# A change to a kernel

A Trainium2 kernel in raw Bass. Each change is traced through the code before it is run; then its result is given, and at the end why.

## The kernel

This version passes the check below. Parts that the changes do not touch are left out, as marked.

~~~python
import math
from contextlib import ExitStack
import concourse.bass as bass
from concourse import mybir
F32 = mybir.dt.float32
F32R = mybir.dt.float32r
I32 = mybir.dt.int32
ALU = mybir.AluOpType
ACT = mybir.ActivationFunctionType
AX_X = mybir.AxisListType.X
ds = bass.ds
P = 128
# ... lines 13 to 18 left out
class At:
    def __init__(self, loop, off, unroll):
        self.loop, self.off, self.unroll = loop, off, unroll
# ... lines 22 to 26 left out
    def turn(self, ring):
        assert self.unroll % ring == 0
        return self.off // ring if self.loop is None else self.loop * (self.unroll // ring) + self.off // ring
    def slot(self, ring):
        assert self.unroll % ring == 0
        return self.off % ring
    def within(self, count):
        return self.loop is not None or 0 <= self.off < count
    def reuses(self, ring):
        return self.loop is not None or self.off >= ring
def hold(eng, passed):
    eng.sem_inc(passed, 1)
def run_steps(eng, first, count, unroll, head, tail, step):
    loops = max(0, (count - tail - head) // unroll)
    if loops < 2:
        loops = 0
    for n in range(first, head):
        step(At(None, n, unroll))
    if loops:
        with eng.Fori(0, loops) as i:
            for r in range(unroll):
                step(At(i, head + r, unroll))
    for n in range(head + loops * unroll, count):
        step(At(None, n, unroll))
# ... lines 51 to 53 left out
):
    L, D = x.shape
    F = W1T.shape[1]
    E = TW1T.shape[0]
    N = 32
    Q = P // N
    G = D // Q
    CH = L // P
    KD = D // P
    FT = F // P
    BG = P // Q
    NBATCH = G // BG
    TB = 4
    BT = TB * P
    NBLK = CH // TB
    POW = 8
    scratch = lambda name, shape: nc.dram_tensor(name, shape, F32, kind="Internal").ap()
    powers_d = scratch("powers_d", (G, P, 2, P))
    kernel_d = scratch("kernel_d", (D, 2 * P))
# ... lines 73 to 78 stand in the diff
            ps = lambda name, shape: ctx.enter_context(nc.psum_tensor(name, shape, F32))
            sem = lambda name: ctx.enter_context(nc.semaphore(name))
            return sb, ps, sem
        sb, _, _ = tensors(whole)
        ident = sb("ident", [P, P])
        minus_half = sb("minus_half", [P, 1])
        def three_pass(out_, pairs, lhs, rhs, free=None):
            last = None
            for k in range(pairs):
                lh, ll = lhs(k)
                rh, rl = rhs(k)
                for m, (a, b) in enumerate(((lh, rh), (lh, rl), (ll, rh))):
                    last = nc.tensor.matmul(out_, a, b, start=(k == 0 and m == 0),
                                            stop=(k == pairs - 1 and m == 2))
            return last
        with ExitStack() as conv:
            sb, _, _ = tensors(conv)
# ... lines 96 to 102 left out
            with ExitStack() as ctx:
                sb, ps, sem = tensors(ctx)
# ... lines 105 to 184 left out
                    def _(sp):
                        sp.dma_start(w_stage, in_WT.rearrange("(k p) h -> p k h", p=P)).then_inc(w_loaded, 16)
                        def load(s):
                            if s.reuses(4):
                                sp.wait_ge(xn_ready, s.n - 3)
                            sp.dma_start(x_t[:, s.slot(4), :], x_rev[ds(s.n, 1)].rearrange("a p d -> (a p) d")
                                         ).then_inc(x_loaded[s.slot(4)], 16)
                        run_steps(sp, 0, CH, 4, 4, 4, load)
# ... lines 193 to 412 left out
                        def step(s):
                            c = s + 3
                            if c.within(CH):
                                pool.wait_ge(var_ready, c.n + 1)
                                i = c.slot(4)
                                nc.gpsimd.tensor_tensor(rstd[:, i], var[:, i], minus_half[:, :],
                                                        ALU.pow).then_inc(rstd_ready, 1)
# ... lines 420 to 430 left out
            with ExitStack() as ctx:
# ... lines 432 to 466 left out
                XN = CH * Q
# ... lines 468 to 474 left out
                with nc.Block() as block:
# ... lines 476 to 497 left out
                        def turn(g, local, b):
                            r = g.slot(4)
                            pe.wait_ge(pg_loaded[r], 16 * load_of(g, "in", b).turn(4) + 16)
                            pe.wait_ge(v_ready, g.n + 1)
                            for m in range(2):
                                last = nc.tensor.transpose(vp[:, g.slot(2), m * P:(m + 1) * P], pg[:, r, m], ident[:, :])
                            last.then_inc(v_turned, 1)
                            for m in range(2):
                                last = nc.tensor.matmul(kp[:, ds(local * Q, Q)], pg[:, r, m],
                                                        tap_weights[:, m, ds(g.n, 1), :].rearrange("p a q -> p (a q)"),
                                                        start=(m == 0), stop=(m == 1), skip_group_check=True)
                            last.then_inc(pg_used, 1)
# ... lines 510 to 607 left out
                    def _(dve):
# ... lines 609 to 611 left out
                        for kind, b in ORDER:
# ... lines 613 to 633 left out
                            def scale(n):
# ... lines 635 to 639 left out
                            def step(c):
                                first = c.loop is None and c.off == 0
# ... lines 642 to 649 left out
                                nc.vector.tensor_tensor(scan_a[:, :, :], scan_a[:, :, :], scan_b[:, :, :],
                                                        ALU.add).then_inc(scan_sum, 1)
# ... lines 652 to 654 left out
                                nc.vector.tensor_tensor(state(n + 1), state(n + 1), scan_a[:, :, :],
                                                        ALU.add).then_inc(scan_sum, 1)
# ... lines 657 to 661 left out
                    def _(pool):
# ... lines 663 to 668 left out
                        for kind, b in ORDER:
                            if kind == "out":
# ... lines 671 to 673 left out
                                with pool.Fori(0, BG // 4) as i:
                                    for r in range(4):
                                        g = group(i, r, b)
                                        pool.wait_ge(y_ready, g.n + 3)
                                        hold(pool, b_passed["pool"])
                                        nc.gpsimd.tensor_tensor(
                                            carry[:, g.slot(2), :, 1:CH, :],
                                            states[:, b % XR, 0:CH - 1, :, ds(i * 4 + r, 1)]
                                            .rearrange("p c m a -> p m (c a)").unsqueeze(3).to_broadcast([P, 2, CH - 1, Q]),
# ... lines 683 to 689 stand in the diff
            out_bias = sb("out_bias", [P, D])
            y_t, xc = sb("y_t", [P, 2, TB, D]), sb("xc", [P, 2, TB, D])
            g_f = sb("g_f", [P, 2, BT])
            g_hi, g_lo = sb("g_hi", [P, 2, KD, BT], F32R), sb("g_lo", [P, 2, KD, BT], F32R)
            th, za_b, v_f = sb("th", [P, 2, BT]), sb("za_b", [P, 2, BT]), sb("v_f", [P, 2, BT])
            v_hi, v_lo = sb("v_hi", [P, 2, KD, BT], F32R), sb("v_lo", [P, 2, KD, BT], F32R)
# ... lines 696 to 710 left out
            stat, aggr, var_c, root = ([sem(f"{n}_{w}") for w in ("x", "r", "x1")] for n in ("stat", "aggr", "var", "root"))
# ... lines 712 to 720 left out
            with nc.Block() as block:
                @block.sync
                def _(sp):
# ... lines 724 to 753 left out
                def _(pe):
                    def step(m):
                        if m.loop is None and m.off == 0:
                            pe.wait_ge(wstep, 4)
                        if m.within(CH):
# ... lines 759 to 763 left out
                            for half in range(2):
                                cols = slice(half * D + o * P, half * D + (o + 1) * P)
                                last = three_pass(zp[:, m.slot(2), half], KD,
# ... lines 767 to 930 left out
                def _(pool):
# ... lines 932 to 936 left out
                    def step(m):
                        a = m + (-5)
                        if a.within(CH):
                            bs, j = of_block(a)
                            pool.wait_ge(rn_ready, a.n + 1)
                            if a.reuses(8) and j == 0:
                                pool.wait_ge(x1_saved[bs], 16 * a.turn(8))
                            nc.gpsimd.tensor_tensor(x1_t[:, bs, j], rn[:, a.slot(2)], xc[:, bs, j],
                                                    ALU.add).then_inc(x1_ready, 1)
# ... lines 946 to 949 left out
                        if a.within(CH):
# ... lines 951 to 953 left out
                            nc.gpsimd.tensor_tensor(xnb[:, a.slot(2)], xn_c[:, a.slot(2)], out_bias[:, :],
                                                    ALU.add).then_inc(xnb_ready, 1)
                            root_of(1, a)
                        a = m + (-5)
                        if a.within(CH):
# ... lines 959 to 964 stand in the diff
            m2_hi, m2_lo = sb("m2_hi", [P, FT, D], F32R), sb("m2_lo", [P, FT, D], F32R)
# ... lines 966 to 971 stand in the diff
                gt_hi, gt_lo = sb("gt_hi", [P, KD, D], F32R), sb("gt_lo", [P, KD, D], F32R)
                gate_bias = sb("gate_bias", [P, KD])
                x2_in = sb("x2_in", [P, 2, KD, BT])
                xg_hi, xg_lo = sb("xg_hi", [P, 2, KD, BT], F32R), sb("xg_lo", [P, 2, KD, BT], F32R)
                relu = sb("relu", [P, BT])
                hp = ps("hp", [P, 4, 512])
# ... lines 978 to 982 left out
                with nc.Block() as block:
                    @block.sync
                    def _(sp):
                        sp.dma_start(gs[:, :, :], gate_w1T.rearrange("(k p) o -> p k o", p=P)).then_inc(gw_loaded, 16)
                        sp.dma_start(gate_bias[:, :], gate_b1).then_inc(gb_loaded, 16)
                        x2T_b = x2T_d.rearrange("(k p) t -> p k t", p=P)
                        def step(s):
                            if s.reuses(2):
                                sp.wait_ge(xg_lo_ready, s.n - 1)
                            sp.dma_start(x2_in[:, s.slot(2)], x2T_b[:, :, ds(s.n * BT, BT)]
                                         ).then_inc(xg_loaded[s.slot(2)], 16)
                        run_steps(sp, 0, NBLK, 2, 2, 2, step)
                    @block.scalar
                    def _(act):
                        act.wait_ge(gw_loaded, 16)
                        nc.scalar.activation(gt_hi[:, :, :], gs[:, :, :], ACT.Copy).then_inc(gsplit, 1)
                        act.wait_ge(gb_loaded, 16)
                        def step(s):
                            a = s + 1
                            if a.within(NBLK):
                                act.wait_ge(xg_loaded[a.slot(2)], 16 * a.turn(2) + 16)
# ... lines 1004 to 1007 left out
                            if s.within(NBLK):
                                for o in range(KD):
# ... lines 1010 to 1013 left out
                                    nc.scalar.activation(relu[:, :], hp[:, o], ACT.Relu, bias=gate_bias[:, o:o + 1],
                                                         scale=1.0, accum_out=gate_sum[:, o, ds(s.n, 1)]
# ... lines 1016 to 1018 left out
                    def _(dve):
                        dve.wait_ge(gsplit, 1)
                        nc.vector.tensor_tensor(gt_lo[:, :, :], gs[:, :, :], gt_hi[:, :, :].bitcast(F32),
                                                ALU.subtract).then_inc(gsplit, 1)
                        def step(s):
                            dve.wait_ge(xg_hi_ready, s.n + 1)
                            i = s.slot(2)
                            nc.vector.tensor_tensor(xg_lo[:, i], x2_in[:, i], xg_hi[:, i].bitcast(F32),
                                                    ALU.subtract).then_inc(xg_lo_ready, 1)
                        run_steps(dve, 0, NBLK, 2, 2, 2, step)
                    @block.tensor
                    def _(pe):
                        pe.wait_ge(gsplit, 2)
                        def step(s):
                            pe.wait_ge(xg_lo_ready, s.n + 1)
                            for o in range(KD):
                                if s.reuses(1):
                                    pe.wait_ge(h_summed, 4 * (s.n - 1) + o + 1)
                                cols = slice(o * P, (o + 1) * P)
                                three_pass(hp[:, o], KD, lambda k: (gt_hi[:, k, cols], gt_lo[:, k, cols]),
                                           lambda k: (xg_hi[:, s.slot(2), k], xg_lo[:, s.slot(2), k])
                                           ).then_inc(h_ready, 1)
# ... lines 1041 to 1048 stand in the diff
                tb1, tb2 = sb("tb1", [P, E, FT]), sb("tb2", [P, E, D])
                gp = ps("gp", [P, 512])
                small_loaded, g_step, g_prod, g_ready, bias_step = (
                    sem("small_loaded"), sem("g_step"), sem("g_prod"), sem("gate_ready"), sem("bias_step"))
                expert_loaded = [sem(f"expert_loaded{e}") for e in range(E)]
                base_loaded = [sem(f"base_loaded{i}") for i in range(2)]
                mix_step, mix_hi, mix_lo = sem("mix_step"), sem("mix_hi"), sem("mix_lo")
                mix_passed = sem("mix_passed")
# ... lines 1057 to 1084 stand in the diff
                    def _(act):
                        act.dma_start(gw2[:, :, :], gate_w2T.rearrange("(k p) e -> p k e", p=P)).then_inc(small_loaded, 16)
                        act.dma_start(gb2[:, :], gate_b2.partition_broadcast(P)).then_inc(small_loaded, 16)
                        act.dma_start(mb1[:, :], b1).then_inc(small_loaded, 16)
                        act.dma_start(mb2[:, :], b2.partition_broadcast(P)).then_inc(small_loaded, 16)
                        act.dma_start(tb1[:, :, :], Tb1T).then_inc(small_loaded, 16)
# ... lines 1091 to 1100 stand in the diff
                        pe.wait_ge(g_step, 3)
                        for k in range(KD):
                            last = nc.tensor.matmul(gp[:, 0:E], g_wide[:, k], gw2[:, k], start=(k == 0), stop=(k == KD - 1))
                        last.then_inc(g_prod, 1)
                    @block.vector
                    def _(dve):
                        dve.sem_inc(mix_step, 2 * E)
# ... lines 1108 to 1115 left out
                        nc.vector.tensor_tensor(gate[:, :], gp[:, 0:E], gb2[:, :], ALU.add).then_inc(g_ready, 1)
                        dve.wait_ge(g_ready, 1)
                        count = 0
                        for e in range(E):
                            for dst, src in ((mb1, tb1), (mb2, tb2)):
                                if count > 1:
                                    dve.wait_ge(bias_step, count - 1)
                                nc.vector.scalar_tensor_tensor(dst[:, :], src[:, e], gate[:, e:e + 1], dst[:, :],
# ... lines 1124 to 1130 stand in the diff
                                    dve.wait_ge(expert_loaded[e], 16 * s.n + 16)
                                    if e:
                                        dve.wait_ge(mix_step, (s.n + 2) * E + e)
                                    nc.vector.scalar_tensor_tensor(mixed[:, r], expert[:, e], gate[:, e:e + 1],
# ... lines 1135 to 1147 stand in the diff
                xf_hi, xf_lo = sb("xf_hi", [P, KD, BT], F32R), sb("xf_lo", [P, KD, BT], F32R)
                h_f = sb("h_f", [P, 2, BT])
                h_hi, h_lo = sb("h_hi", [P, 4, BT], F32R), sb("h_lo", [P, 4, BT], F32R)
                o_t, x1_f, fin = sb("o_t", [P, TB, D]), sb("x1_f", [P, TB, D]), sb("fin", [P, TB, D])
# ... lines 1152 to 1169 stand in the diff
                        x2T_b = x2T_d.rearrange("(k p) t -> p k t", p=P)
                        x1_b = x1_d.rearrange("(b j) p d -> b p j d", j=TB)
                        out_b_ = out.rearrange("(b j p) d -> b p j d", j=TB, p=P)
                        def one(ap, n):
                            return ap[ds(n, 1)].rearrange("a p j d -> (a p) j d")
                        def step(s):
                            b = s + 1
                            if b.within(NBLK):
                                if b.reuses(1):
                                    sp.wait_ge(xf_lo_ready, b.n)
                                sp.dma_start(x2_f[:, :, :], x2T_b[:, :, ds(b.n * BT, BT)]).then_inc(x2f_loaded, 16)
                            b = s + (-1)
                            if s.within(NBLK):
# ... lines 1183 to 1188 stand in the diff
                        run_steps(sp, -1, NBLK + 1, 1, 2, 2, step)
                        sp.wait_ge(fin_saved, 16 * NBLK)
                    @block.tensor
                    def _(pe):
                        def inner(m):
                            if not m.within(NM):
                                return
                            b, f = block_of(m)
                            if f == 0:
# ... lines 1198 to 1204 stand in the diff
                            if not m.within(NM):
                                return
                            b, f = block_of(m)
# ... lines 1208 to 1223 stand in the diff
                                inner(m)
                                outer(m + (-LAG))
                        tiles(pe, step)
                    @block.scalar
                    def _(act):
# ... lines 1229 to 1235 stand in the diff
                                split(0, True)
                                return
                            if not m.within(NM):
                                return
                            b, f = block_of(m)
                            act.wait_ge(h1_ready, m.n + 1)
# ... lines 1242 to 1253 stand in the diff
                    def _(dve):
                        def split(b):
                            dve.wait_ge(xf_hi_ready, b + 1)
                            nc.vector.tensor_tensor(xf_lo[:, :, :], x2_f[:, :, :], xf_hi[:, :, :].bitcast(F32),
                                                    ALU.subtract).then_inc(xf_lo_ready, 1)
                        def step(m):
# ... lines 1260 to 1262 left out
                            b, f = block_of(m)
                            if m.within(NM):
                                dve.wait_ge(h_hi_ready, m.n + 1)
                                if m.reuses(4):
                                    dve.wait_ge(mm2_done, m.n - 3)
# ... lines 1268 to 1283 stand in the diff
                                nc.vector.bn_stats(stf[:, j], o_t[:, j]).then_inc(statf, 1)
                                dve.wait_ge(statf, c * TB + j + 1)
                                hold(dve, f_held)
                                nc.vector.bn_aggr(mvf[:, j], stf[:, j]).then_inc(aggrf, 1)
                                dve.wait_ge(aggrf, c * TB + j + 1)
                                nc.vector.tensor_scalar(varf[:, j], mvf[:, j, 1:2], EPS, None, ALU.add).then_inc(var_f, 1)
                            j -= 1
                            if 0 <= j < TB:
                                dve.wait_ge(root_f, c * TB + j + 1)
# ... lines 1293 to 1296 left out
                    def _(pool):
                        def step(s):
                            pool.wait_ge(x1f_loaded, 16 * s.n + 16)
                            if s.reuses(1):
                                pool.wait_ge(fin_saved, 16 * s.n)
                            for j in range(TB):
                                pool.wait_ge(var_f, s.n * TB + j + 1)
                                nc.gpsimd.tensor_tensor(rstdf[:, j], varf[:, j], minus_half[:, :],
                                                        ALU.pow).then_inc(root_f, 1)
                                pool.wait_ge(norm_f, s.n * TB + j + 1)
                                nc.gpsimd.tensor_tensor(fin[:, j], o_t[:, j], x1_f[:, j], ALU.add).then_inc(fin_ready, 1)
                        pool.sem_inc(fin_ready, TB)
                        run_steps(pool, 0, NBLK, 1, 2, 2, step)
def laid_out(a):
# ... lines 1311 to 1313 left out
    L, D = x.shape
    E, F, _ = a["L0_ffn_TW1"].shape
    N = a["L0_attn_C"].shape[1]
    Q, G = P // N, D * N // P
# ... lines 1318 to 1359 left out
~~~

## The check

Each version is built for the chip and then run in the instruction-level simulator with its race detector on. The run must end, and the outputs must be finite and agree with the reference within bounds. A version can fail by a data race, a semaphore race, a deadlock, NaN or inf, wrong values, a read of memory that it has not written, or a refusal by the build. The simulator fills memory that was never written with NaN and refuses most reads of bytes that still belong to an earlier tile.

## Change 1, to the kernel above

~~~diff
--- before.py
+++ after.py
@@ -73,6 +73,7 @@
     y_d = scratch("y_d", (CH, P, D))
     x1_d = scratch("x1_d", (CH, P, D))
     x2T_d = scratch("x2T_d", (D, L))
+    part_d = scratch("part_d", (NBLK, P, TB, D))
     with ExitStack() as whole:
         def tensors(ctx):
             sb = lambda name, shape, dt=F32: ctx.enter_context(nc.sbuf_tensor(name, shape, dt))
@@ -683,7 +684,11 @@
                                             head_mask[:, :].unsqueeze(1).unsqueeze(1).to_broadcast([P, 2, CH - 1, Q]),
                                             ALU.mult).then_inc(carry_ready, 1)
         with ExitStack() as ctx:
-            sb, ps, sem = tensors(ctx)
+            sb, ps, _ = tensors(ctx)
+            semaphores = []
+            def sem(name):
+                semaphores.append(nc.alloc_semaphore(name=name))
+                return semaphores[-1]
             gw_hi, gw_lo = sb("gw_hi", [P, KD, 2 * D], F32R), sb("gw_lo", [P, KD, 2 * D], F32R)
             ow_hi, ow_lo = sb("ow_hi", [P, KD, D], F32R), sb("ow_lo", [P, KD, D], F32R)
             glu_bias, half_bias = sb("glu_bias", [P, 2 * KD]), sb("half_bias", [P, KD])
@@ -959,6 +964,8 @@
                             root_of(2, a)
                     pool.wait_ge(bl, 32)
                     quarters(pool, step)
+            nc.clear_and_free_semaphores(semaphores)
+            nc.all_engine_barrier()
         with ExitStack() as ffn:
             sb, _, _ = tensors(ffn)
             m1_hi, m1_lo = sb("m1_hi", [P, KD, F], F32R), sb("m1_lo", [P, KD, F], F32R)
@@ -966,6 +973,18 @@
             mb1, mb2 = sb("mb1", [P, FT]), sb("mb2", [P, D])
             gate_sum = sb("gate_sum", [P, KD, NBLK])
             gate = sb("gate", [P, E])
+            PC = D
+            PARTS = F // PC
+            FT1 = FT // PARTS
+            assert FT1 == KD
+            def piece_of(weight, wide, part, n):
+                if weight == 0:
+                    return wide.rearrange("(k p) (c f) -> c k p f", p=P, f=PC)[part, ds(n, 1)].rearrange("a p f -> (a p) f")
+                return wide.rearrange("(t p) h -> t p h", p=P)[ds(n + part * FT1, 1)].rearrange("a p h -> (a p) h")
+            def place(weight, half, part, n):
+                if weight == 0:
+                    return half[:, ds(n, 1), part * PC:(part + 1) * PC].rearrange("p a f -> p (a f)")
+                return half[:, ds(n + part * FT1, 1), :].rearrange("p a f -> p (a f)")
             with ExitStack() as ctx:
                 sb, ps, sem = tensors(ctx)
                 gs = sb("gs", [P, KD, D])
@@ -1041,8 +1060,7 @@
                         run_steps(pe, 0, NBLK, 2, 2, 2, step)
             with ExitStack() as ctx:
                 sb, ps, sem = tensors(ctx)
-                PC = F // 2
-                PIECES = KD * F // PC
+                PIECES = KD
                 expert, base_w, mixed = sb("expert", [P, E, PC]), sb("base_w", [P, 2, PC]), sb("mixed", [P, 2, PC])
                 g_mean, g_wide = sb("g_mean", [P, KD]), sb("g_wide", [P, KD, P])
                 gw2, gb2 = sb("gw2", [P, KD, E]), sb("gb2", [P, E])
@@ -1057,28 +1075,17 @@
                 def pieces(eng, weight, step):
                     with eng.Fori(0, PIECES // 2) as i:
                         for r in range(2):
-                            step(At(i + weight * (PIECES // 2), r, 2), i, r)
-                def piece_of(weight, wide, i, r):
-                    if weight == 0:
-                        return wide.rearrange("(k p) (r f) -> k r p f", p=P, r=2)[ds(i, 1), r].rearrange("a p f -> (a p) f")
-                    return wide.rearrange("(i r q p) h -> i r p q h", p=P, r=2, q=2)[ds(i, 1), r].rearrange(
-                        "a p q h -> (a p) q h")
-                def to(weight, tile):
-                    return tile if weight == 0 else tile.rearrange("p (q h) -> p q h", q=2)
-                def place(weight, half, i, r):
-                    if weight == 0:
-                        return half[:, ds(i, 1), r * PC:(r + 1) * PC].rearrange("p a f -> p (a f)")
-                    return half[:, ds(i * 4 + 2 * r, 2), :].rearrange("p a f -> p (a f)")
+                            step(At(i + weight * (PIECES // 2), r, 2), i * 2 + r)
                 with nc.Block() as block:
                     @block.sync
                     def _(sp):
                         for weight, (W, TW) in enumerate(((W1T, TW1T), (W2T, TW2T))):
-                            def step(s, i, r):
+                            def step(s, n):
                                 sp.wait_ge(mix_step, s.n * E + 1)
-                                sp.dma_start(to(weight, base_w[:, r]), piece_of(weight, W, i, r)).then_inc(base_loaded[r], 16)
+                                sp.dma_start(base_w[:, s.slot(2)], piece_of(weight, W, 0, n)).then_inc(base_loaded[s.slot(2)], 16)
                                 for e in range(E):
                                     sp.wait_ge(mix_step, (s.n + 1) * E + e + 1)
-                                    sp.dma_start(to(weight, expert[:, e]), piece_of(weight, TW[e], i, r)
+                                    sp.dma_start(expert[:, e], piece_of(weight, TW[e], 0, n)
                                                  ).then_inc(expert_loaded[e], 16)
                             pieces(sp, weight, step)
                     @block.scalar
@@ -1091,10 +1098,10 @@
                         act.dma_start(tb2[:, :, :].rearrange("p e d -> p (e d)"),
                                       Tb2.rearrange("e d -> (e d)").partition_broadcast(P)).then_inc(small_loaded, 16)
                         for weight, hi in enumerate((m1_hi, m2_hi)):
-                            def step(s, i, r):
+                            def step(s, n):
                                 act.wait_ge(mix_step, (s.n + 3) * E)
                                 hold(act, mix_passed)
-                                nc.scalar.activation(place(weight, hi, i, r), mixed[:, r], ACT.Copy).then_inc(mix_hi, 1)
+                                nc.scalar.activation(place(weight, hi, 0, n), mixed[:, s.slot(2)], ACT.Copy).then_inc(mix_hi, 1)
                             pieces(act, weight, step)
                     @block.tensor
                     def _(pe):
@@ -1124,7 +1131,8 @@
                                                                ALU.mult, ALU.add).then_inc(bias_step, 1)
                                 count += 1
                         for weight, (hi, lo) in enumerate(((m1_hi, m1_lo), (m2_hi, m2_lo))):
-                            def step(s, i, r):
+                            def step(s, n):
+                                r = s.slot(2)
                                 dve.wait_ge(base_loaded[r], 16 * s.turn(2) + 16)
                                 dve.wait_ge(mix_lo, s.n + 1)
                                 for e in range(E):
@@ -1135,13 +1143,199 @@
                                                                    base_w[:, r] if e == 0 else mixed[:, r],
                                                                    ALU.mult, ALU.add).then_inc(mix_step, 1)
                                 dve.wait_ge(mix_hi, s.n + 1)
-                                nc.vector.tensor_tensor(place(weight, lo, i, r), mixed[:, r],
-                                                        place(weight, hi, i, r).bitcast(F32),
+                                nc.vector.tensor_tensor(place(weight, lo, 0, n), mixed[:, r],
+                                                        place(weight, hi, 0, n).bitcast(F32),
                                                         ALU.subtract).then_inc(mix_lo, 1)
                             pieces(dve, weight, step)
                     @block.gpsimd
                     def _(pool):
                         pool.sem_inc(mix_lo, 2)
+            with ExitStack() as ctx:
+                sb, ps, sem = tensors(ctx)
+                x2_f = sb("x2_p", [P, KD, BT])
+                xf_hi, xf_lo = sb("xp_hi", [P, KD, BT], F32R), sb("xp_lo", [P, KD, BT], F32R)
+                h_f = sb("h_p", [P, 2, BT])
+                h_hi, h_lo = sb("hp_hi", [P, 4, BT], F32R), sb("hp_lo", [P, 4, BT], F32R)
+                part_t = sb("part_t", [P, TB, D])
+                RING = 6
+                expert, base_w, mixed = sb("expert_r", [P, RING, PC]), sb("base_r", [P, 2, PC]), sb("mixed_r", [P, 2, PC])
+                hp1, opp = ps("hp1", [P, 4, 512]), ps("opp", [P, TB, 512])
+                x2p_loaded, part_saved = sem("x2p_loaded"), sem("part_saved")
+                xf_hi_ready, xf_lo_ready, h1_ready, hf_ready, h_hi_ready, h_lo_ready, mm2_done, part_ready = (
+                    sem(n) for n in ("xp_hi_ready", "xp_lo_ready", "h1_ready_p", "hp_ready", "hp_hi_ready", "hp_lo_ready",
+                                     "mm2_done_p", "part_ready"))
+                expert_in = [sem(f"expert_in{i}") for i in range(RING)]
+                base_in = [sem(f"base_in{i}") for i in range(2)]
+                added, hi_mixed, lo_mixed, mix_held = (sem(n) for n in ("added", "hi_mixed", "lo_mixed", "mix_held"))
+                NM = NBLK * FT1
+                LAG = 2
+                OTHER = 2 * (PARTS - 1)
+                SPAN = NM // KD
+                ADDS = OTHER * E // SPAN
+                assert ADDS * SPAN == OTHER * E and (ADDS * SPAN) % RING == 0
+                def tiles(eng, step, first=-1):
+                    run_steps(eng, first, NM + FT1, SPAN, FT1, 2 * FT1, step)
+                def block_of(m):
+                    return At(m.loop, m.off // FT1, SPAN // FT1), m.off % FT1
+                def additions(m):
+                    for i in range(ADDS):
+                        a = At(m.loop, m.off * ADDS + i, SPAN * ADDS)
+                        yield a, At(a.loop, a.off // E, OTHER), a.off % E
+                def finished(m):
+                    return [x for _, x, e in additions(m + -1) if e == E - 1] if m.loop is not None or m.off > 0 else []
+                def where(x):
+                    s = x.off % OTHER
+                    return s // (PARTS - 1), s % (PARTS - 1) + 1, (
+                        x.off // OTHER if x.loop is None else x.loop + x.off // OTHER)
+                with nc.Block() as block:
+                    @block.sync
+                    def _(sp):
+                        x2T_b = x2T_d.rearrange("(k p) t -> p k t", p=P)
+                        def step(m):
+                            b, f = block_of(m)
+                            if m.loop is None and m.off == -1:
+                                b, f = At(None, -1, SPAN // FT1), FT1 - 1
+                            n = b + 1
+                            if f == FT1 - 1 and n.within(NBLK):
+                                if n.reuses(1):
+                                    sp.wait_ge(xf_lo_ready, n.n)
+                                sp.dma_start(x2_f[:, :, :], x2T_b[:, :, ds(n.n * BT, BT)]).then_inc(x2p_loaded, 16)
+                            if m.within(NM):
+                                for a, x, e in additions(m):
+                                    weight, part, number = where(x)
+                                    W, TW = ((W1T, TW1T), (W2T, TW2T))[weight]
+                                    sp.wait_ge(added, a.n + 1)
+                                    if e == 0:
+                                        sp.dma_start(base_w[:, x.slot(2)], piece_of(weight, W, part, number)
+                                                     ).then_inc(base_in[x.slot(2)], 16)
+                                    sp.dma_start(expert[:, a.slot(RING)], piece_of(weight, TW[e], part, number)
+                                                 ).then_inc(expert_in[a.slot(RING)], 16)
+                            if f == LAG and b.reuses(1) and (b + -1).within(NBLK):
+                                sp.wait_ge(part_ready, b.n * TB)
+                                sp.dma_start(part_d[ds((b + -1).n, 1)].rearrange("a p j d -> (a p) j d"), part_t[:, :, :]
+                                             ).then_inc(part_saved, 16)
+                        tiles(sp, step)
+                        sp.wait_ge(part_saved, 16 * NBLK)
+                    @block.tensor
+                    def _(pe):
+                        def inner(m):
+                            if not m.within(NM):
+                                return
+                            b, f = block_of(m)
+                            if f == 0:
+                                pe.wait_ge(xf_lo_ready, b.n + 1)
+                            if m.reuses(4):
+                                pe.wait_ge(hf_ready, m.n - 3)
+                            cols = slice(f * P, (f + 1) * P)
+                            three_pass(hp1[:, m.slot(4)], KD, lambda k: (m1_hi[:, k, cols], m1_lo[:, k, cols]),
+                                       lambda k: (xf_hi[:, k], xf_lo[:, k])).then_inc(h1_ready, 1)
+                        def outer(m):
+                            if not m.within(NM):
+                                return
+                            b, f = block_of(m)
+                            pe.wait_ge(h_lo_ready, m.n + 1)
+                            s4 = m.slot(4)
+                            for j in range(TB):
+                                if f == 0 and b.reuses(1):
+                                    pe.wait_ge(part_ready, (b.n - 1) * TB + j + 1)
+                                toks = slice(j * P, (j + 1) * P)
+                                passes = ((h_hi, m2_hi), (h_hi, m2_lo), (h_lo, m2_hi))
+                                for n, (l, r) in enumerate(passes):
+                                    last = nc.tensor.matmul(opp[:, j], l[:, s4, toks], r[:, f],
+                                                            start=(f == 0 and n == 0), stop=(f == FT1 - 1 and n == 2))
+                            last.then_inc(mm2_done, 1)
+                        def step(m):
+                            if m.off % FT1 == 0:
+                                outer(m + (-LAG))
+                                inner(m)
+                            else:
+                                inner(m)
+                                outer(m + (-LAG))
+                        tiles(pe, step, first=0)
+                    @block.scalar
+                    def _(act):
+                        def split(n):
+                            act.wait_ge(x2p_loaded, 16 * n.n + 16)
+                            if n.reuses(1):
+                                act.wait_ge(h1_ready, n.n * FT1)
+                            nc.scalar.activation(xf_hi[:, :, :], x2_f[:, :, :], ACT.Copy).then_inc(xf_hi_ready, 1)
+                        def step(m):
+                            if m.loop is None and m.off == -1:
+                                split(At(None, 0, SPAN // FT1))
+                                return
+                            b, f = block_of(m)
+                            if m.within(NM):
+                                act.wait_ge(h1_ready, m.n + 1)
+                                if m.reuses(2):
+                                    act.wait_ge(h_lo_ready, m.n - 1)
+                                nc.scalar.activation(h_f[:, m.slot(2)], hp1[:, m.slot(4)], ACT.Gelu_apprx_tanh,
+                                                     bias=mb1[:, f:f + 1], scale=1.0).then_inc(hf_ready, 1)
+                                act.wait_ge(hf_ready, m.n + 1)
+                                if m.reuses(4):
+                                    act.wait_ge(mm2_done, m.n - 3)
+                                nc.scalar.activation(h_hi[:, m.slot(4)], h_f[:, m.slot(2)], ACT.Copy).then_inc(h_hi_ready, 1)
+                                if f == FT1 - 1 and (b + 1).within(NBLK):
+                                    split(b + 1)
+                            if m.loop is None and m.off > NM:
+                                return
+                            for x in finished(m):
+                                weight, part, number = where(x)
+                                act.wait_ge(added, RING + E + x.n * E)
+                                hold(act, mix_held)
+                                nc.scalar.activation(place(weight, (m1_hi, m2_hi)[weight], part, number),
+                                                     mixed[:, x.slot(2)], ACT.Copy).then_inc(hi_mixed, 1)
+                        tiles(act, step)
+                    @block.vector
+                    def _(dve):
+                        dve.sem_inc(added, RING)
+                        dve.sem_inc(lo_mixed, 2)
+                        def split(n):
+                            dve.wait_ge(xf_hi_ready, n.n + 1)
+                            nc.vector.tensor_tensor(xf_lo[:, :, :], x2_f[:, :, :], xf_hi[:, :, :].bitcast(F32),
+                                                    ALU.subtract).then_inc(xf_lo_ready, 1)
+                        def step(m):
+                            if m.loop is None and m.off == -1:
+                                split(At(None, 0, SPAN // FT1))
+                                return
+                            b, f = block_of(m)
+                            if m.within(NM):
+                                dve.wait_ge(h_hi_ready, m.n + 1)
+                                if m.reuses(4):
+                                    dve.wait_ge(mm2_done, m.n - 3)
+                                nc.vector.tensor_tensor(h_lo[:, m.slot(4)], h_f[:, m.slot(2)],
+                                                        h_hi[:, m.slot(4)].bitcast(F32),
+                                                        ALU.subtract).then_inc(h_lo_ready, 1)
+                                if f == FT1 - 1 and (b + 1).within(NBLK):
+                                    split(b + 1)
+                            if f == LAG - 1 and b.reuses(1) and (b + -1).within(NBLK):
+                                dve.wait_ge(mm2_done, b.n * FT1)
+                                if b.reuses(2):
+                                    dve.wait_ge(part_saved, 16 * (b.n - 1))
+                                for j in range(TB):
+                                    nc.vector.tensor_tensor(part_t[:, j], opp[:, j], mb2[:, :],
+                                                            ALU.add).then_inc(part_ready, 1)
+                            if m.within(NM):
+                                for a, x, e in additions(m):
+                                    r = x.slot(2)
+                                    if e == 0:
+                                        dve.wait_ge(base_in[r], 16 * x.turn(2) + 16)
+                                        dve.wait_ge(lo_mixed, x.n + 1)
+                                    else:
+                                        dve.wait_ge(added, a.n + RING)
+                                    dve.wait_ge(expert_in[a.slot(RING)], 16 * a.turn(RING) + 16)
+                                    nc.vector.scalar_tensor_tensor(mixed[:, r], expert[:, a.slot(RING)], gate[:, e:e + 1],
+                                                                   base_w[:, r] if e == 0 else mixed[:, r],
+                                                                   ALU.mult, ALU.add).then_inc(added, 1)
+                            if m.loop is None and m.off > NM:
+                                return
+                            for x in finished(m):
+                                weight, part, number = where(x)
+                                hi, lo = ((m1_hi, m1_lo), (m2_hi, m2_lo))[weight]
+                                dve.wait_ge(hi_mixed, x.n + 1)
+                                nc.vector.tensor_tensor(place(weight, lo, part, number), mixed[:, x.slot(2)],
+                                                        place(weight, hi, part, number).bitcast(F32),
+                                                        ALU.subtract).then_inc(lo_mixed, 1)
+                        tiles(dve, step)
             with ExitStack() as ctx:
                 sb, ps, sem = tensors(ctx)
                 x2_f = sb("x2_f", [P, KD, BT])
@@ -1152,18 +1346,20 @@
                 stf, mvf = sb("stf", [P, TB, 6]), sb("mvf", [P, TB, 2])
                 varf, rstdf = sb("varf", [P, TB, 1]), sb("rstdf", [P, TB, 1])
                 hp2, opf = ps("hp2", [P, 4, 512]), ps("opf", [P, TB, 512])
-                x2f_loaded, x1f_loaded, fin_saved = sem("x2f_loaded"), sem("x1f_loaded"), sem("fin_saved")
+                x2f_loaded, x1f_loaded, part_loaded, fin_saved = (
+                    sem("x2f_loaded"), sem("x1f_loaded"), sem("part_loaded"), sem("fin_saved"))
                 xf_hi_ready, xf_lo_ready, h1_ready, hf_ready, h_hi_ready, h_lo_ready, mm2_done = (
                     sem(n) for n in ("xf_hi_ready", "xf_lo_ready", "h1_ready", "hf_ready", "h_hi_ready", "h_lo_ready",
                                      "mm2_done"))
                 ot_ready, statf, aggrf, var_f, root_f, norm_f, fin_ready, f_held = (
                     sem(n) for n in ("ot_ready", "statf", "aggrf", "var_f", "root_f", "norm_f", "fin_ready", "f_held"))
-                NM = NBLK * FT
+                T = FT - FT1
+                NM = NBLK * T
                 LAG = 2
                 def tiles(eng, step):
-                    run_steps(eng, -1, NM + FT // 2, FT, FT, FT + FT // 2, step)
+                    run_steps(eng, -1, NM + T // 2, T, T, T + T // 2, step)
                 def block_of(m):
-                    return (m.off // FT if m.loop is None else m.loop + m.off // FT), m.off % FT
+                    return (m.off // T if m.loop is None else m.loop + m.off // T), m.off % T
                 with nc.Block() as block:
                     @block.sync
                     def _(sp):
@@ -1183,6 +1379,8 @@
                                 if s.reuses(1):
                                     sp.wait_ge(fin_ready, (s.n + 1) * TB)
                                 sp.dma_start(x1_f[:, :, :], one(x1_b, s.n)).then_inc(x1f_loaded, 16)
+                                sp.dma_start(o_t[:, :, :], part_d[ds(s.n, 1)].rearrange("a p j d -> (a p) j d")
+                                             ).then_inc(part_loaded, 16)
                             if b.within(NBLK):
                                 sp.wait_ge(fin_ready, (b.n + 2) * TB)
                                 sp.dma_start(one(out_b_, b.n), fin[:, :, :]).then_inc(fin_saved, 16)
@@ -1198,7 +1396,7 @@
                                 pe.wait_ge(xf_lo_ready, b + 1)
                             if m.reuses(4):
                                 pe.wait_ge(hf_ready, m.n - 3)
-                            cols = slice(f * P, (f + 1) * P)
+                            cols = slice((FT1 + f) * P, (FT1 + f + 1) * P)
                             three_pass(hp2[:, m.slot(4)], KD, lambda k: (m1_hi[:, k, cols], m1_lo[:, k, cols]),
                                        lambda k: (xf_hi[:, k], xf_lo[:, k])).then_inc(h1_ready, 1)
                         def outer(m):
@@ -1208,16 +1406,16 @@
                             pe.wait_ge(h_lo_ready, m.n + 1)
                             s4 = m.slot(4)
                             for j in range(TB):
-                                if f == 0 and m.reuses(FT):
+                                if f == 0 and m.reuses(T):
                                     pe.wait_ge(ot_ready, (b - 1) * TB + j + 1)
                                 toks = slice(j * P, (j + 1) * P)
                                 passes = ((h_hi, m2_hi), (h_hi, m2_lo), (h_lo, m2_hi))
                                 for n, (l, r) in enumerate(passes):
-                                    last = nc.tensor.matmul(opf[:, j], l[:, s4, toks], r[:, f],
-                                                            start=(f == 0 and n == 0), stop=(f == FT - 1 and n == 2))
+                                    last = nc.tensor.matmul(opf[:, j], l[:, s4, toks], r[:, FT1 + f],
+                                                            start=(f == 0 and n == 0), stop=(f == T - 1 and n == 2))
                             last.then_inc(mm2_done, 1)
                         def step(m):
-                            if m.off % FT == 0:
+                            if m.off % T == 0:
                                 outer(m + (-LAG))
                                 inner(m)
                             else:
@@ -1229,7 +1427,7 @@
                         def split(b, first):
                             act.wait_ge(x2f_loaded, 16 * b + 16)
                             if not first:
-                                act.wait_ge(h1_ready, b * FT)
+                                act.wait_ge(h1_ready, b * T)
                             nc.scalar.activation(xf_hi[:, :, :], x2_f[:, :, :], ACT.Copy).then_inc(xf_hi_ready, 1)
                         def step(m):
                             if m.loop is None and m.off == -1:
@@ -1242,12 +1440,12 @@
                             if m.reuses(2):
                                 act.wait_ge(h_lo_ready, m.n - 1)
                             nc.scalar.activation(h_f[:, m.slot(2)], hp2[:, m.slot(4)], ACT.Gelu_apprx_tanh,
-                                                 bias=mb1[:, f:f + 1], scale=1.0).then_inc(hf_ready, 1)
+                                                 bias=mb1[:, FT1 + f:FT1 + f + 1], scale=1.0).then_inc(hf_ready, 1)
                             act.wait_ge(hf_ready, m.n + 1)
                             if m.reuses(4):
                                 act.wait_ge(mm2_done, m.n - 3)
                             nc.scalar.activation(h_hi[:, m.slot(4)], h_f[:, m.slot(2)], ACT.Copy).then_inc(h_hi_ready, 1)
-                            if f == FT - 1 and (m + FT).within(NM):
+                            if f == T - 1 and (m + T).within(NM):
                                 split(b + 1, False)
                         tiles(act, step)
                     @block.vector
@@ -1268,16 +1466,16 @@
                                 nc.vector.tensor_tensor(h_lo[:, m.slot(4)], h_f[:, m.slot(2)],
                                                         h_hi[:, m.slot(4)].bitcast(F32),
                                                         ALU.subtract).then_inc(h_lo_ready, 1)
-                                if f == FT - 1 and (m + FT).within(NM):
+                                if f == T - 1 and (m + T).within(NM):
                                     split(b + 1)
-                            if not m.reuses(FT) or not (m + (-FT)).within(NM):
+                            if not m.reuses(T) or not (m + (-T)).within(NM):
                                 return
                             c = b - 1
                             if f == LAG - 1:
-                                dve.wait_ge(mm2_done, b * FT)
-                                dve.wait_ge(fin_ready, b * TB)
+                                dve.wait_ge(mm2_done, b * T)
+                                dve.wait_ge(part_loaded, 16 * b)
                                 for j in range(TB):
-                                    nc.vector.tensor_tensor(o_t[:, j], opf[:, j], mb2[:, :], ALU.add).then_inc(ot_ready, 1)
+                                    nc.vector.tensor_tensor(o_t[:, j], opf[:, j], o_t[:, j], ALU.add).then_inc(ot_ready, 1)
                             j = f - LAG
                             if 0 <= j < TB:
                                 dve.wait_ge(ot_ready, c * TB + j + 1)
~~~

### Trace

1. Hunks in order.
 - `part_d` (NBLK,P,TB,D) is added in DRAM.
 - The GLU phase takes semaphores from `nc.alloc_semaphore`, then runs `clear_and_free_semaphores` and a barrier.
 - `PC = D`, `PARTS`, `FT1`, `piece_of` and `place` are defined for pieces of one `k` by D.
 - The mixing phase now mixes only part 0, KD pieces per weight.
 - A new phase computes FFN part 0 into `part_t` and `part_d`. It also mixes parts 1.. through `expert_r` (6 slots), `base_r`, `mixed_r`, `added`, `hi_mixed` and `lo_mixed`.
 - The last phase uses `T = FT - FT1` tiles, loads `part_d` into `o_t` (`part_loaded`), and adds `opf` onto it.

2. Sizes. The gate phase waits on `4 * (s.n - 1) + o + 1` while producing KD increments per block, so KD = 4 and D = 512. In the passing last phase, normalising token tile j uses `j = f - LAG` and then `j -= 1`, so j = 3 falls on f = 6. The old tail ran f up to FT//2 - 1, which must be at least 6, so FT >= 14. `assert FT1 == KD` with FT = 4*PARTS leaves FT = 16, 20 and so on. The four m1/m2 tensors take 4*FT*2 KiB, which is 128 KiB at FT = 16 and 160 KiB at 20. The gate phase adds 8+16+16+32+2 = 74 KiB, which makes 234 KiB at FT = 20, above trn2's 224 KiB partition. So FT = 16, F = 2048, PARTS = 4, FT1 = 4 and T = 12.

3. Space of the new phase: x2_p 8, xp 16, h_p 4, hp 16, part_t 8, expert_r 12, base 4, mixed 4, which is 72 KiB. The gate phase beside the same `ffn` tensors already takes 74 KiB, so this fits. PSUM: `hp1` takes 4 banks and `opp` 4, eight in all, the same as the last phase.

4. GLU semaphores. Is the clear ordered after the waits? It follows the exit of `nc.Block()`, and a barrier follows it. What the exit of a Block emits is not printed, so no finding rests on it.

5. Reduced mixing. PIECES = 4, Fori(0,2) with r 0..1, n = 2i+r, and `At(i + weight*2, r, 2)` gives s.n 0..3 and then 4..7. `base_loaded[r]` counts 16*turn+16. `place(0,..)` writes columns 0:512 of row n, and `place(1,..)` writes m2 tile n. Part 0 is complete before the new phase reads it.

6. New phase, FFN side. The PE reads `m1[:, k, 0:512]` and `m2[:, 0..3]`, while the mixers write parts 1..3 only, so the two are disjoint. The `opp` evacuation for block b-1 is at f = 1 of block b and waits `mm2_done >= 4b`. The PE posts that at step 4b+1, before `outer(4b)` at step 4b+2, which waits `part_ready`. `part_t` reuse waits `part_saved >= 16*(b-1)`. These close.

7. New phase, ring. `added` starts at 6. SP waits a.n+1, so real additions through a.n-6 are done and the slot is free. DVE with e > 0 waits a.n+6, its own previous result. ACT waits 6+E+x.n*E, meaning piece x is complete. All of these close.

8. Is the two-slot `mixed` guard reachable in DVE's own order? DVE runs `dve.sem_inc(lo_mixed, 2)`, and at e == 0 of piece x `dve.wait_ge(lo_mixed, x.n + 1)`. Piece 2 needs 3, so it needs the low half of piece 0. That low half is issued by `for x in finished(m)`, which covers pieces ended in step m-1 and stands after the additions of step m. L and E are not printed, so try E = 4, NBLK = 8. Then OTHER = 6, SPAN = 8, ADDS = 3. Step 0 has a = 0..2, and step 1 has a = 3..5 (piece 0 ends at a = 3). Step 2 has a = 6, 7, 8, and a = 8 is piece 2 with e = 0, so DVE waits `lo_mixed >= 3` while the count is 2. The only increment that could raise it is DVE's own low half of piece 0, later in this same step 2. DVE would stop for ever.

9. Other sizes. For NBLK = 4, E = 4, ADDS = 6: piece 0 ends in step 0, a = 8 is in step 1, and the low half of piece 0 comes at the end of step 1, so it hangs too. For NBLK = 8, E = 8, ADDS = 6: piece 0 ends in step 1, a = 16 is in step 2, and the low half comes at the end of step 2, again a hang. For NBLK = 16, E = 8, ADDS = 3: piece 0 ends in step 2 and piece 2 starts in step 5, which is free. So the self-wait holds for the smaller sizes but depends on values not printed.

10. Last phase, `o_t`. SP loads block s after `fin_ready >= (s.n+1)*TB`, which with the initial TB means all `fin` of block s-1 are done, so `o_t` is free. DVE waits `part_loaded >= 16*b` for c = b-1. The add takes one PSUM input and one SBUF input, which is legal. The removed `fin_ready` wait is covered by the load's own wait. `part_d` was written before: SP ends the earlier phase on `part_saved >= 16*NBLK`. This closes.

11. Last phase, trip counts. `run_steps(eng, -1, NM + T // 2, T, T, T + T // 2, step)` with T = 12 has count NM+6, head 12, tail 18 and loops NBLK-2 (unrolled if below 2). The straight end runs off = NM-12 .. NM+5. A middle block's f = 0..11 includes f = 6, so the normalisation of c = b-1, j = 3 is reached.

12. Final trips: off NM+0..NM+5 gives f = 0..5 with c = NBLK-1.
 - f = 1: `ot_ready` is posted for all four tiles.
 - f = 2..5: bn_stats, bn_aggr and `var_f` for j = 0..3.
 - After `j -= 1`: f = 3 handles j = 0, f = 4 handles j = 1, f = 5 handles j = 2.
 - f = 6 would handle j = 3, but the range ends before it. In the old code FT//2 = 8 gave f = 0..7, which included 6.

 The body under `dve.wait_ge(root_f, c * TB + j + 1)` is left out. It is the only normalising stage after `root_f`, and Pool's next wait is on `norm_f`.

13. Consequence. In its last trip Pool does `var_f >= 4*NBLK` (posted at f = 5), writes `rstdf[:, 3]`, then waits `norm_f >= 4*NBLK`. Only 4*NBLK-1 normalisations were issued, so it never passes. `fin_ready` stays one short of `(b.n + 2) * TB` for b = NBLK-1, so SP neither stores the last block nor reaches 16*NBLK on `fin_saved`. This holds for any NBLK and E.

14. Weighing. If step 8 applies, DVE blocks itself in the part phase. If the sizes avoid that, the last phase still hangs on the missing f = 6 trip, which is certain on every schedule. No ordering fault was found before either point. Forecast: a deadlock.

Verdict before the run: it deadlocks (chance of passing: 4 in 100).

### Result

The version deadlocked.

~~~text
DeadlockException: Deadlock detected!
simulate(): machine quiescent with 6 timeline(s) still parked — deadlock:
  The program has branches, so an instruction said to be still to come may never run.
  Core 0: PL is stuck at I-16957 (TensorTensor, kernel.py:1505): norm_f (Sem226) is 63 and must be >= 64. Everything found on this core that adds to it has run; DVE I-16842 (TensorScalarPtr, kernel.py:1491) is the last in program order.
  Core 0: SP is stuck at I-15283 (DMACopy, kernel.py:1386): fin_ready (Sem227) is 67 and must be >= 68. PL I-16957 (TensorTensor, kernel.py:1505) would add 1, but PL is stuck at it.
  Core 0: DVE is stuck at I-16968 (EventSemaphore, just after kernel.py:1491): barrier_Pool_Activation_PE_DVE_SP_release (Sem97) is 0 and must be >= 1. PL I-16973 (EventSemaphore) would add 4, but comes 4 instructions after I-16957, where PL is stuck.
  Core 0: ACT is stuck at I-16964 (EventSemaphore, just after kernel.py:1447): barrier_Pool_Activation_PE_DVE_SP_release (Sem97) is 0 and must be >= 1. PL I-16973 (EventSemaphore) would add 4, but comes 4 instructions after I-16957, where PL is stuck.
  Core 0: PE is stuck at I-16966 (EventSemaphore, just after kernel.py:1414): barrier_Pool_Activation_PE_DVE_SP_release (Sem97) is 0 and must be >= 1. PL I-16973 (EventSemaphore) would add 4, but comes 4 instructions after I-16957, where PL is stuck.
~~~

## Trying a fix

Steps 12 and 13 found this fault: `norm_f` is 63 and must be 64, and `fin_ready` is 67 against 68, so NBLK is 16. In `tiles`, `T // 2` gives six closing trips. The repair must supply `LAG + TB + 1`, which is seven.

~~~diff
--- before.py
+++ after.py
@@ -1358,5 +1358,5 @@
                 LAG = 2
                 def tiles(eng, step):
-                    run_steps(eng, -1, NM + T // 2, T, T, T + T // 2, step)
+                    run_steps(eng, -1, NM + LAG + TB + 1, T, T, T + LAG + TB + 1, step)
                 def block_of(m):
                     return (m.off // T if m.loop is None else m.loop + m.off // T), m.off % T
~~~

The straight end now reaches f = 6, where `j -= 1` gives 3, so the last normalisation raises `norm_f` to 64 and Pool and SP can finish. Count and tail grow together, so `loops` stays at NBLK - 2 = 14. On the added trip PE and ACT are stopped by `m.within(NM)`. The run already got through the mixing beside part 0; the remaining risk is the comparison of outputs, which the deadlock kept from view. Chance of passing: 91 in 100.

The patched version passed the check.

The run confirms the patch: the version ends and its outputs agree with the reference; it was not run on a chip. The patch cures the fault, since the missing normalisation is now issued. It adds no line that waits and gives up no part of the change; the added trip issues the existing `root_f` wait for the last tile. For sizes such as NBLK = 8 with E = 4, the two-slot `lo_mixed` guard of steps 8 and 9 would still need mending; this run does not test it.

## Why change 1 failed

The rule comes from the code and the message: a wait for a count passes only if enough increments are issued, whatever the schedule. Before the change FT // 2 = 8 closing trips reached f = 7, one more than the deepest stage needs, which protected the same lines. By the code, a chip would wait for ever as well, as no instruction supplies the 64th increment.

The trace in hindsight. Steps 12 and 13 decided it. Step 12 inferred the left-out body under the `root_f` wait, and the message confirms that DVE's `TensorScalarPtr` adds to `norm_f`. Step 4 left the Block exit open; the program got past it.

Step 8's self-wait on `lo_mixed` was conditional. At NBLK = 16 the assert `ADDS * SPAN == OTHER * E` makes E a multiple of 8 and ADDS = 3E/8. Piece 0 then ends in step 2, its low half follows in step 3, and piece 2 starts in step 5, so DVE does not block itself. The patched version keeps those lines unchanged and passes; the smaller sizes of steps 8 and 9 were not run.

To carry over. When a software-pipelined loop's period or depth changes, recompute the drain from the deepest stage's offset: here the last normalisation falls at LAG + TB, so at least LAG + TB + 1 trips must follow the first `NM`, whatever half a period happens to be.
